# A change to a kernel

A Trainium2 kernel in Tile for eight cores. Each change is traced through the code before it is run; then its result is given, and at the end why.

## The inputs

From the reference program:

~~~python
kernel_name = 'mk_seq_preln_d1_jaxref_r4_71c0b6'
~~~

The reference program's inputs, by name, type and shape, before any split over the cores:

~~~text
L0_attn_X: bfloat16 [8, 512, 256]
L0_attn_Wq: bfloat16 [256, 1024]
L0_attn_Wk: bfloat16 [256, 256]
L0_attn_Wv: bfloat16 [256, 256]
L0_attn_Wo: bfloat16 [1024, 256]
L0_ffn_ln1_g: bfloat16 [256]
L0_ffn_ln1_b: bfloat16 [256]
L0_ffn_w1: bfloat16 [1024, 256]
L0_ffn_b1: bfloat16 [1024]
L0_ffn_ln2_g: bfloat16 [1024]
L0_ffn_ln2_b: bfloat16 [1024]
L0_ffn_w2: bfloat16 [256, 1024]
L0_ffn_b2: bfloat16 [256]
~~~

## The kernel

This version passes the check below.

~~~python
from contextlib import ExitStack
import ml_dtypes
import numpy as np
import concourse.bass as bass
from concourse import mybir
from concourse.libnrt import PhysicalAddress, get_dma_mask_from_physical, logical_to_physical_core_id
BF = mybir.dt.bfloat16
F32 = mybir.dt.float32
ALU = mybir.AluOpType
ACT = mybir.ActivationFunctionType
AX = mybir.AxisListType
ET = mybir.EngineType
NT = 7
QW = 55
KW = 122
EPS = 1e-5
BIG = 1e30
def input_shard_spec():
    return {"L0_attn_X": (("core_a", "core_b", "hbm"), None, None)}
def bcast(ap, dims):
    return bass.AP(tensor=ap.tensor, offset=ap.offset, ap=[ap.ap[0]] + dims)
def kernel(tc, ins, outs):
    nc = tc.nc
    x = ins["L0_attn_X"]
    out = outs[0]
    q = np.arange(64)[:, None]
    k = np.arange(128)[None, :]
    ok0 = k <= q
    ok1 = (k <= q + 64) & ((k < 4) | (k >= q + 1))
    j = k - 4
    ok2 = (j < 0) | ((q <= j) & (j <= q + 63))
    ml = np.stack([np.where(o, 0.0, -BIG) for o in (ok0, ok1, ok2)], 1)
    ml = np.concatenate([ml, ml], 0).astype(ml_dtypes.bfloat16)
    qq = np.arange(512)[:, None]
    kk_ = np.arange(512)[None, :]
    mf = np.where((kk_ <= qq) & ((kk_ < 4) | (kk_ >= qq - 63)), 0.0, -3e38).astype(ml_dtypes.bfloat16)
    ident_d = nc.inline_tensor(np.eye(128).astype(ml_dtypes.bfloat16), name="ident_c")
    ml_d = nc.inline_tensor(ml.reshape(128, 384), name="maskl_c")
    mf_d = nc.inline_tensor(mf, name="maskf_c")
    with (
        tc.sbuf_pool(name="const", bufs=1) as cp,
        tc.sbuf_pool(name="work", bufs=2) as wp,
        tc.psum_pool(name="psum", bufs=1) as pp,
        ExitStack() as es,
    ):
        xt = cp.tile([128, 4, 256], BF, name="xt")
        xv = x[0].rearrange("(i p) d -> p i d", p=128)
        nc.sync.dma_start(out=xt[:, 0:2, :], in_=xv[:, 0:2, :])
        nc.scalar.dma_start(out=xt[:, 2:4, :], in_=xv[:, 2:4, :])
        ident = cp.tile([128, 128], BF, name="ident")
        nc.scalar.dma_start(out=ident[:], in_=ident_d[:, :])
        wk = cp.tile([128, 2, 256], BF, name="wk")
        wv = cp.tile([128, 2, 256], BF, name="wv")
        wq = cp.tile([128, 2, 1024], BF, name="wq")
        nc.scalar.dma_start(out=wk[:], in_=ins["L0_attn_Wk"].rearrange("(k p) n -> p k n", p=128))
        wqv = ins["L0_attn_Wq"].rearrange("(k p) (cc half c d) -> k cc half p c d", p=128, cc=2, half=2, c=4)
        wqd = wq[:].rearrange("p k (cc c half d) -> k cc half p c d", cc=2, half=2, c=4)
        for cc in range(2):
            for half in range(2):
                for kk in range(2):
                    nc.sync.dma_start(out=wqd[kk, cc, half], in_=wqv[kk, cc, half])
        nc.scalar.dma_start(out=wv[:], in_=ins["L0_attn_Wv"].rearrange("(k p) n -> p k n", p=128))
        maskl = cp.tile([128, 3, 128], BF, name="maskl")
        nc.sync.dma_start(out=maskl[:].rearrange("p a b -> p (a b)"), in_=ml_d[:, :])
        pid = nc.gpsimd.partition_id()
        own = cp.tile([128, 512], BF, name="own")
        og = cp.tile([128, 2], BF, name="og")
        nc.gpsimd.dma_start(out=own[:, 0:256], in_=ins["L0_ffn_w1"][bass.ds(pid * 128, 128), :])
        vecs = cp.tile([32, 128], BF, name="vecs")
        nc.vector.memset(vecs[:], 0.0)
        for name, r0, n in (
            ("ln1_g", 0, 2),
            ("ln1_b", 2, 2),
            ("b1", 4, 8),
            ("ln2_g", 12, 8),
            ("ln2_b", 20, 8),
            ("b2", 28, 2),
        ):
            nc.sync.dma_start(
                out=vecs[r0 : r0 + n, :],
                in_=ins["L0_ffn_" + name].rearrange("(n p) -> n p", p=128),
            )
        wo = cp.tile([128, 8, 256], BF, name="wo")
        wov = ins["L0_attn_Wo"].rearrange("(cc half c d) n -> cc half d c n", cc=2, half=2, c=4, d=64)
        for cc in range(2):
            for half in range(2):
                nc.sync.dma_start(
                    out=wo[half * 64 : half * 64 + 64, cc * 4 : cc * 4 + 4, :], in_=wov[cc, half]
                )
        maskf = cp.tile([128, 4, 512], BF, name="maskf")
        nc.sync.dma_start(out=maskf[:], in_=mf_d.rearrange("(i p) n -> p i n", p=128))
        ones = cp.tile([128, 128], BF, name="ones")
        nc.vector.memset(ones[:], 1.0)
        ones32 = cp.tile([128, 128], F32, name="ones32")
        nc.vector.memset(ones32[:], 1.0)
        mhalf = cp.tile([128, 2], F32, name="mhalf")
        nc.vector.memset(mhalf[:], -0.5)
        xT = cp.tile([128, 2, 520], BF, name="xT")
        qT = cp.tile([128, 8, 520], BF, name="qT")
        kp = cp.tile([128, 2, 520], BF, name="kp")
        vn = cp.tile([128, 4, 4, 65], BF, name="vn")
        v = cp.tile([128, 8, 4, 65], BF, name="v")
        rall = cp.tile([128, 9, 2, 4], F32, name="rall")
        w2g = cp.tile([128, 8, 256], BF, name="w2g")
        for t in (xT[:, :, 512:520], qT[:, :, 512:520], kp[:, :, 512:520]):
            nc.vector.memset(t, 0.0)
        for t in (vn[:, :, :, 64:65], rall[:]):
            nc.vector.memset(t, 1.0)
        def warm(n):
            wt = pp.tile([128, 512], F32, name="warm", tag="s", bufs=2)
            for i in range(n):
                nc.tensor.matmul(
                    wt[:], lhsT=ones[:], rhs=bcast(ones[:, 0:1], [[0, 4], [1, 128]]), start=True, stop=True
                )
        wall = cp.tile([128, 8, 772], BF, name="wall")
        mineW = cp.tile([128, 772], BF, name="mineW")
        aall = cp.tile([128, 8, 2], F32, name="aall")
        every = [cp.tile([128, 8, 256], BF, name="every%d" % i) for i in range(4)]
        mine = [cp.tile([128, 256], BF, name="mine%d" % i) for i in range(4)]
        cl = es.enter_context(
            tc.collective(
                replica_groups=[list(range(8))],
                shared_outs=[aall[:], wall[:]] + [e[:] for e in every],
                sems=6,
            )
        )
        st4 = cp.tile([128, 4, 6], F32, name="st4")
        mv4 = cp.tile([128, 4, 2], F32, name="mv4")
        rs4 = cp.tile([128, 4], F32, name="rs4")
        xn = cp.tile([128, 4, 256], BF, name="xn")
        def norm1_stats():
            for h in range(2):
                for i in (2 * h, 2 * h + 1):
                    nc.vector.bn_stats(out=st4[:, i, :], in_=xt[:, i, :])
                for i in (2 * h, 2 * h + 1):
                    nc.vector.bn_aggr(out=mv4[:, i, :], in_=st4[:, i, :])
                rs = rs4[:, 2 * h : 2 * h + 2]
                nc.vector.tensor_scalar(
                    out=rs, in0=mv4[:, 2 * h : 2 * h + 2, 1], scalar1=EPS, scalar2=None, op0=ALU.add
                )
                nc.gpsimd.tensor_tensor(out=rs, in0=rs, in1=mhalf[:], op=ALU.pow)
                if h == 1:
                    nc.gpsimd.dma_start(
                        out=own[:, 256:512].rearrange("p (c h) -> p c h", c=2),
                        in_=ins["L0_ffn_w2"].rearrange("(c p) h -> p c h", p=128)[:, :, bass.ds(pid * 128, 128)],
                    )
        def norm1(h):
            pT = pp.tile([128, 2, 256], BF, name="pT", tag="s", bufs=2)
            for e in range(2):
                i = 2 * h + e
                nc.vector.tensor_scalar(
                    out=xn[:, i, :],
                    in0=xt[:, i, :],
                    scalar1=mv4[:, i, 0:1],
                    scalar2=rs4[:, i : i + 1],
                    op0=ALU.subtract,
                    op1=ALU.mult,
                )
                for c in range(2):
                    nc.tensor.transpose(
                        pT[:, c, e * 128 : e * 128 + 128], xn[:, i, c * 128 : c * 128 + 128], ident[:]
                    )
            dst = xT[:, :, h * 256 : h * 256 + 256]
            if h == 0:
                nc.vector.tensor_copy(out=dst, in_=pT[:])
            else:
                nc.scalar.copy(out=dst, in_=pT[:])
        def queries(h, c):
            pq = pp.tile([128, 2, 256], F32, name="pq", tag="o" if h == 0 and c < 4 else "y", bufs=2)
            for e in range(2):
                for kk in range(2):
                    nc.tensor.matmul(
                        pq[:, e, :],
                        lhsT=wq[:, kk, (c + e) * 128 : (c + e) * 128 + 128],
                        rhs=xT[:, kk, h * 256 : h * 256 + 256],
                        start=kk == 0,
                        stop=kk == 1,
                    )
            dst = qT[:, c : c + 2, h * 256 : h * 256 + 256]
            if h == 1 or c % 4 == 0:
                nc.scalar.copy(out=dst, in_=pq[:])
            else:
                nc.vector.tensor_copy(out=dst, in_=pq[:])
        kA = cp.tile([128, 2, NT, KW], BF, name="kA")
        def keys():
            for cc in range(2):
                pk = pp.tile([128, 512], F32, name="pk", tag="s", bufs=2)
                for kk in range(2):
                    nc.tensor.matmul(
                        pk[:],
                        lhsT=wk[:, kk, cc * 128 : cc * 128 + 128],
                        rhs=xT[:, kk, 0:512],
                        start=kk == 0,
                        stop=kk == 1,
                    )
                if cc == 0:
                    nc.scalar.copy(out=kp[:, cc, 0:512], in_=pk[:])
                else:
                    nc.vector.tensor_copy(out=kp[:, cc, 0:512], in_=pk[:])
            for cc in range(2):
                nc.vector.tensor_copy(out=kA[:, cc, :, 0:4], in_=bcast(kp[:, cc, 0:4], [[0, NT], [1, 4]]))
                nc.vector.tensor_copy(
                    out=kA[:, cc, :, 4:KW], in_=bcast(kp[:, cc, 65:66], [[QW, NT], [1, 118]])
                )
        def vals(t2):
            pv = pp.tile([128, 2, 4, 64], F32, name="pv", tag="o", bufs=2)
            for e in range(2):
                t = t2 * 2 + e
                for kk in range(2):
                    nc.tensor.matmul(
                        pv[:, e, :, :],
                        lhsT=xT[:, kk, t * 128 : t * 128 + 128],
                        rhs=wv[:, kk, :],
                        start=kk == 0,
                        stop=kk == 1,
                    )
            dst = vn[:, t2 * 2 : t2 * 2 + 2, :, 0:64]
            if t2 == 0:
                nc.scalar.copy(out=dst, in_=pv[:])
            else:
                nc.vector.tensor_copy(out=dst, in_=pv[:])
        def windows():
            nc.sync.dma_start(
                out=v[0:4, 1:8].rearrange("p t a b -> p t (a b)"), in_=bcast(vn[0:4, 0], [[0, 7], [1, 260]])
            )
            for t in range(1, 8):
                a = 65 + QW * (t - 1)
                b = min(a + 118, 512)
                m = (a // 128 + 1) * 128
                for lo, hi in ((a, m), (m, b)):
                    if lo < hi:
                        r = 4 + lo - a
                        nc.sync.dma_start(
                            out=v[r : r + hi - lo, t].rearrange("p a b -> p (a b)"),
                            in_=vn[lo % 128 : lo % 128 + hi - lo, lo // 128].rearrange("p a b -> p (a b)"),
                        )
        yT = cp.tile([128, 8, 520], BF, name="yT")
        units = [(0, 0, 64, 0, 64), (0, 1, 128, 64, 64)] + [
            (t, 2, KW - t // 7, 73 + QW * t, QW) for t in range(1, 8)
        ]
        def scores(ui):
            t, mi, nk, q0, nq = units[ui]
            ps = pp.tile([128, 2, 512], F32, name="ps_s", tag="s", bufs=2)
            for half in range(2):
                hs = slice(half * 64, half * 64 + nq)
                nc.tensor.matmul(
                    ps[0:nk, half, 0 : 8 * nq],
                    lhsT=maskl[hs, mi, 0:nk],
                    rhs=bcast(ident[hs, half * 64 : half * 64 + 1], [[0, 8], [1, nq]]),
                    start=True,
                    stop=False,
                )
            for cc in range(2):
                for half in range(2):
                    hs = slice(half * 64, half * 64 + 64)
                    nc.tensor.matmul(
                        ps[0:nk, half, cc * 4 * nq : (cc + 1) * 4 * nq],
                        lhsT=kp[hs, cc, 0:nk] if t == 0 else kA[hs, cc, t - 1, 0:nk],
                        rhs=qT[hs, cc * 4 : cc * 4 + 4, q0 : q0 + nq],
                        start=False,
                        stop=cc == 1,
                    )
            p = wp.tile([128, 2, 512], BF, name="p", bufs=3)
            nc.scalar.activation(
                out=p[0:nk, :, 0 : 8 * nq], in_=ps[0:nk, :, 0 : 8 * nq], func=ACT.Exp, scale=0.125
            )
            return p
        yns = {}
        def values(ui, pm):
            t, mi, nk, q0, nq = units[ui]
            yn = wp.tile([128, 2, 2, 2, 64], BF, name="yn", bufs=4)
            yns[ui] = yn
            pos = []
            if ui >= 7:
                both = pp.tile([128, 2, 512], F32, name="po_s", tag="s", bufs=2)
            for cc in range(2):
                if ui >= 7:
                    po = both[:, cc, 0:260].rearrange("p (a b d) -> p a b d", a=2, b=2)
                else:
                    po = pp.tile([128, 2, 2, 65], F32, name="po", tag="o", bufs=2)
                pos.append(po)
                for half in range(2):
                    for hp in range(2):
                        o = cc * 4 * nq + hp * 2 * nq
                        nc.tensor.matmul(
                            po[0 : 2 * nq, hp, half, :],
                            lhsT=pm[0:nk, half, o : o + 2 * nq],
                            rhs=(v[0:nk, t] if t else vn[0:nk, 0])[:, cc * 2 + half, :],
                            start=True,
                            stop=True,
                        )
            for cc in range(2):
                nc.vector.reciprocal(
                    out=rall[0 : 2 * nq, ui, cc, :].rearrange("p (a b) -> p a b", a=2),
                    in_=pos[cc][0 : 2 * nq, :, :, 64],
                )
            for cc in range(2):
                nc.vector.tensor_tensor(
                    out=yn[0 : 2 * nq, cc].rearrange("p a b d -> p (a b) d"),
                    in0=pos[cc][0 : 2 * nq].rearrange("p a b d -> p (a b) d")[:, :, 0:64],
                    in1=bcast(rall[0 : 2 * nq, ui, cc, :], [[1, 4], [0, 64]]),
                    op=ALU.mult,
                )
        def turn(ui):
            t, mi, nk, q0, nq = units[ui]
            yn = yns[ui]
            py = pp.tile([128, 8 * 64], BF, name="py", tag="y", bufs=2)
            for cc in range(2):
                for hp in range(2):
                    o = (cc * 4 + hp * 2) * nq
                    nc.tensor.transpose(
                        py[:, o : o + 2 * nq],
                        yn[0 : 2 * nq, cc, hp].rearrange("p b d -> p (b d)"),
                        ident[0 : 2 * nq, 0 : 2 * nq],
                    )
            dst = yT[:, :, q0 : q0 + nq]
            pv = py[:, 0 : 8 * nq].rearrange("p (c q) -> p c q", q=nq)
            if ui == 8:
                nc.vector.tensor_copy(out=dst, in_=pv)
            else:
                nc.scalar.copy(out=dst, in_=pv)
        av = cp.tile([128, 2], F32, name="av")
        vc = cp.tile([128, 32], F32, name="vc")
        vcb = cp.tile([128, 32], BF, name="vcb")
        def ternary_sums():
            asum = cp.tile([128, 2], F32, name="asum")
            junk = cp.tile([128, 512], BF, name="junk")
            for i in range(2):
                fs = slice(i * 256, i * 256 + 256)
                nc.vector.scalar_tensor_tensor(
                    out=junk[:, fs],
                    in0=own[:, fs],
                    scalar=-1.0,
                    in1=own[:, fs],
                    op0=ALU.mult,
                    op1=ALU.max,
                    accum_out=asum[:, i : i + 1],
                )
            cl.remote_dma_broadcast_einops(
                aall[:], asum[:], remote_sem=cl.sems[4], repeat="R p f -> S p R f"
            )
            cl.wait_inc(cl.sems[4], 16, acquire=[aall[:]])
        def ternary_weights():
            pa = pp.tile([128, 8, 2], F32, name="pa", tag="y", bufs=2)
            nc.tensor.matmul(
                pa[:].rearrange("p r w -> p (r w)"),
                lhsT=ones32[:],
                rhs=aall[:].rearrange("p r w -> p (r w)"),
                start=True,
                stop=True,
            )
            thr = cp.tile([128, 4], F32, name="thr")
            nc.vector.tensor_reduce(
                out=av[:], in_=pa[:].rearrange("p r w -> p w r"), axis=AX.X, op=ALU.add
            )
            nc.vector.tensor_scalar(
                out=av[:], in0=av[:], scalar1=1.0 / 262144, scalar2=1e-5, op0=ALU.mult, op1=ALU.max
            )
            nc.vector.tensor_scalar(out=thr[:, 0:2], in0=av[:], scalar1=0.5, scalar2=None, op0=ALU.mult)
            nc.vector.tensor_scalar(out=thr[:, 2:4], in0=av[:], scalar1=-0.5, scalar2=None, op0=ALU.mult)
            lo = cp.tile([128, 512], BF, name="lo")
            hi = cp.tile([128, 512], BF, name="hi")
            hls.extend([lo, hi, thr])
        def ternary_split(i):
            lo, hi, thr = hls
            fs = slice(i * 256, i * 256 + 256)
            nc.gpsimd.tensor_scalar(
                out=lo[:, fs], in0=own[:, fs], scalar1=thr[:, 2 + i : 3 + i], scalar2=None, op0=ALU.is_lt
            )
        def ternary_join(i):
            lo, hi, thr = hls
            fs = slice(i * 256, i * 256 + 256)
            nc.vector.scalar_tensor_tensor(
                out=hi[:, fs], in0=own[:, fs], scalar=thr[:, i : i + 1], in1=lo[:, fs], op0=ALU.is_gt, op1=ALU.subtract
            )
        hls = []
        def ternary_turn():
            hi = hls[1]
            pw = pp.tile([128, 512], BF, name="pw", tag="y", bufs=2)
            for c in range(4):
                nc.tensor.transpose(pw[:, c * 128 : c * 128 + 128], hi[:, c * 128 : c * 128 + 128], ident[:])
            nc.scalar.copy(out=mineW[:, 0:512], in_=pw[:])
            ogf = cp.tile([128, 2], F32, name="ogf")
            nc.vector.tensor_scalar(out=ogf[:], in0=og[:], scalar1=av[:, 1:2], scalar2=None, op0=ALU.mult)
            nc.vector.tensor_copy(out=og2[:], in_=ogf[:])
            nc.vector.tensor_scalar(
                out=mineW[:, 512:768], in0=mineW[:, 256:512], scalar1=ogf[:, 0:1], scalar2=None, op0=ALU.mult
            )
        og2 = cp.tile([128, 2], BF, name="og2")
        def ternary_send():
            pcol = pp.tile([128, 2, 2], F32, name="pcol", tag="y", bufs=2)
            for c in range(2):
                nc.tensor.matmul(
                    pcol[:, c, :],
                    lhsT=mineW[:, 256 + c * 128 : 384 + c * 128],
                    rhs=og2[:],
                    start=True,
                    stop=True,
                )
            nc.vector.tensor_copy(out=mineW[:, 768:772], in_=pcol[:].rearrange("p c k -> p (c k)"))
            cl.remote_dma_broadcast_einops(
                wall[:], mineW[:], remote_sem=cl.sems[5], repeat="R p f -> S p R f"
            )
            cl.wait_inc(cl.sems[5], 16, acquire=[wall[:]])
        bfull = cp.tile([128, 256], F32, name="bfull")
        gs = cp.tile([128, 256], F32, name="gs")
        def vectors():
            pvec = pp.tile([128, 32], BF, name="pvec", tag="y", bufs=2)
            nc.tensor.transpose(pvec[:], vecs[:], ident[0:32, 0:32])
            nc.vector.tensor_copy(out=vc[:], in_=pvec[:])
            nc.vector.tensor_copy(out=vcb[:], in_=vc[:])
        cs = cp.tile([128, 4], BF, name="cs")
        def row_sums():
            csf = cp.tile([128, 4], F32, name="csf")
            nc.vector.tensor_reduce(
                out=csf[:], in_=wall[:, :, 768:772].rearrange("p r k -> p k r"), axis=AX.X, op=ALU.add
            )
            cb = csf[:].rearrange("p (c k) -> p c k", k=2)[:, :, 1]
            nc.vector.tensor_tensor(out=cb, in0=cb, in1=vc[:, 28:30], op=ALU.add)
            nc.vector.tensor_copy(out=cs[:], in_=csf[:])
        def rows():
            pgb = pp.tile([128, 2, 256], F32, name="pgb", tag="y", bufs=2)
            for w in range(2):
                for c in range(2):
                    cols = slice(c * 128, c * 128 + 128)
                    nc.tensor.matmul(
                        pgb[:, w, cols],
                        lhsT=bcast(cs[:, c * 2 + w : c * 2 + w + 1], [[0, 128]]),
                        rhs=ident[:],
                        start=True,
                        stop=True,
                    )
            nc.scalar.activation(out=gs[:], in_=pgb[:, 0, :], func=ACT.Copy, scale=1.0 / 1024)
            nc.scalar.copy(out=bfull[:], in_=pgb[:, 1, :])
        def center(eng, jjs):
            for jj in jjs:
                eng.tensor_tensor(
                    out=w2g[:, jj, :], in0=wall[:, jj, 512:768], in1=gs[:], op=ALU.subtract
                )
        yT4 = yT[:, :, 0:512].rearrange("p c (i q) -> p c i q", q=128)
        x2 = cp.tile([128, 4, 256], F32, name="x2")
        zz = cp.tile([128, 4, 256], BF, name="zz")
        hT = cp.tile([128, 2, 512], BF, name="hT")
        uT = cp.tile([128, 8, 4, 129], BF, name="uT")
        nc.vector.memset(uT[:, :, :, 128:129], 1.0)
        pos = {}
        mvs = {}
        def project(i, cs=range(8), into=None):
            if into is not None:
                pos[0] = into
            elif 0 in cs:
                pos[0] = pp.tile([128, 256], F32, name="pw_o", tag="y", bufs=2)
            if 0 in cs:
                nc.tensor.matmul(pos[0][:], lhsT=ident[:], rhs=xt[:, i, :], start=True, stop=False)
            for c in cs:
                nc.tensor.matmul(pos[0][:], lhsT=yT4[:, c, i, :], rhs=wo[:, c, :], start=False, stop=c == 7)
        def stats(i):
            po = pos[0]
            st = wp.tile([128, 6], F32, name="st", bufs=4)
            mv = wp.tile([128, 2], F32, name="mv", bufs=4)
            rs = wp.tile([128, 1], F32, name="rs", bufs=4)
            nc.vector.bn_stats(out=st[:], in_=po[:])
            nc.vector.bn_aggr(out=mv[:], in_=st[:])
            nc.vector.tensor_scalar(
                out=rs[:], in0=mv[:, 1:2], scalar1=1.0 + EPS, scalar2=EPS * EPS, op0=ALU.mult, op1=ALU.add
            )
            nc.gpsimd.tensor_tensor(out=rs[:], in0=rs[:], in1=mhalf[:, 0:1], op=ALU.pow)
            mvs[0] = (mv, rs)
        def keep(i, eng):
            if eng is nc.scalar:
                eng.copy(out=x2[:, i, :], in_=pos[0][:])
            else:
                eng.tensor_copy(out=x2[:, i, :], in_=pos[0][:])
        def standard(i, src, mvr=None):
            mv, rs = mvs[0] if mvr is None else mvr
            nc.vector.tensor_scalar(
                out=zz[:, i, :], in0=src, scalar1=mv[:, 0:1], scalar2=rs[:], op0=ALU.subtract, op1=ALU.mult
            )
        def addb(i):
            nc.gpsimd.tensor_tensor(out=x2[:, i, :], in0=x2[:, i, :], in1=bfull[:], op=ALU.add)
        def turn_hidden(tiles):
            n = len(tiles) * 128
            ts = slice(tiles[0] * 128, tiles[0] * 128 + n)
            for c in range(2):
                pz = pp.tile([128, 256], BF, name="pz", tag="o", bufs=2)
                for e, i in enumerate(tiles):
                    nc.tensor.transpose(
                        pz[:, e * 128 : e * 128 + 128], zz[:, i, c * 128 : c * 128 + 128], ident[:]
                    )
                if c == 0 or tiles[0] == 0:
                    nc.vector.tensor_scalar(
                        out=hT[:, c, ts],
                        in0=pz[:],
                        scalar1=vc[:, c : c + 1],
                        scalar2=vc[:, 2 + c : 3 + c],
                        op0=ALU.mult,
                        op1=ALU.add,
                    )
                else:
                    nc.scalar.activation(
                        out=hT[:, c, ts],
                        in_=pz[:],
                        func=ACT.Identity,
                        scale=vc[:, c : c + 1],
                        bias=vc[:, 2 + c : 3 + c],
                    )
        def gelu_table():
            nc.scalar.activation(out=junk1[:], in_=ones32[0:1, 0:1], func=ACT.Gelu)
        junk1 = cp.tile([1, 1], F32, name="junk1")
        def hidden(tiles, jjs=range(8)):
            n = len(tiles) * 128
            ts = slice(tiles[0] * 128, tiles[0] * 128 + n)
            for jj in jjs:
                pu = pp.tile([128, 256], F32, name="pu", tag="so"[jj % 2] if tiles[0] == 0 else "o", bufs=2)
                for c in range(2):
                    nc.tensor.matmul(
                        pu[:, 0:n],
                        lhsT=wall[:, jj, c * 128 : c * 128 + 128],
                        rhs=hT[:, c, ts],
                        start=c == 0,
                        stop=c == 1,
                    )
                nc.scalar.activation(
                    out=uT[:, jj, tiles[0] : tiles[0] + len(tiles), 0:128],
                    in_=pu[:, 0:n].rearrange("p (e q) -> p e q", q=128),
                    func=ACT.Gelu,
                    scale=av[:, 0:1],
                    bias=vc[:, 4 + jj : 5 + jj],
                )
        def guard():
            ok = cp.tile([128, 72], F32, name="ok")
            cnt = cp.tile([128, 1], F32, name="cnt")
            rf = rall[:].rearrange("p a b c -> p (a b c)")
            nc.vector.tensor_scalar(out=ok[:], in0=rf, scalar1=1e-30, scalar2=None, op0=ALU.is_gt)
            nc.vector.scalar_tensor_tensor(
                out=ok[:], in0=rf, scalar=1e30, in1=ok[:], op0=ALU.is_lt, op1=ALU.mult, accum_out=cnt[:]
            )
            return cnt
        def verdict(cnt):
            bad = cp.tile([1, 1], mybir.dt.int32, name="bad")
            pc = pp.tile([1, 1], F32, name="pc", tag="s", bufs=2)
            nc.tensor.matmul(pc[:], lhsT=cnt[:], rhs=ones32[:, 0:1], start=True, stop=True)
            nc.vector.tensor_scalar(
                out=bad[:], in0=pc[:], scalar1=128 * 72 - 0.5, scalar2=None, op0=ALU.is_lt
            )
            return bad
        def redo(bad, po2):
            flag = nc.values_load(
                bad[0:1, 0:1], engines=[ET.PE, ET.DVE, ET.Activation, ET.Pool, ET.SP], min_val=0, max_val=1
            )
            with tc.If(flag > 0):
                vp = cp.tile([128, 4, 2, 128], BF, name="vp")
                for t in range(4):
                    pv = pp.tile([128, 256], F32, name="pvf", tag="o", bufs=2)
                    for kk in range(2):
                        nc.tensor.matmul(
                            pv[:],
                            lhsT=xT[:, kk, t * 128 : t * 128 + 128],
                            rhs=wv[:, kk, :],
                            start=kk == 0,
                            stop=kk == 1,
                        )
                    nc.vector.tensor_copy(out=vp[:, t].rearrange("p a b -> p (a b)"), in_=pv[:])
                kf = cp.tile([128, 512], BF, name="kf")
                vf = cp.tile([128, 4, 128], BF, name="vf")
                with tc.For_i(0, 2) as cc:
                    nc.vector.tensor_copy(out=kf[:], in_=kp[:, bass.ds(cc, 1), 0:512])
                    nc.vector.tensor_copy(out=vf[:], in_=vp[:, :, bass.ds(cc, 1), :])
                    with tc.For_i(0, 4) as c4:
                        with tc.For_i(0, 4) as i:
                            exact(kf, vf, cc * 4 + c4, i)
                with tc.For_i(0, 2) as i:
                    ii = bass.ds(i, 1)
                    project(ii)
                    stats(ii)
                    keep(ii, nc.vector)
                    standard(ii, x2[:, ii, :])
                project(2, into=po2)
                turn_hidden([0, 1])
                hidden([0, 1], range(4))
        def exact(kf, vf, c, i):
            qf = wp.tile([128, 128], BF, name="qf", bufs=2)
            qv = qT[:, :, 0:512].rearrange("p c (i q) -> p c i q", q=128)
            nc.vector.tensor_copy(out=qf[:], in_=qv[:, bass.ds(c, 1), bass.ds(i, 1), :])
            for half in range(2):
                hs = slice(half * 64, half * 64 + 64)
                ps = pp.tile([128, 512], F32, name="psf", tag="o", bufs=2)
                nc.tensor.matmul(ps[:], lhsT=qf[hs, :], rhs=kf[hs, :], start=True, stop=True)
                sm = wp.tile([128, 512], F32, name="smf", bufs=2)
                mx = wp.tile([128, 4], F32, name="mxf", bufs=2)
                pr = wp.tile([128, 512], BF, name="prf", bufs=2)
                pt = wp.tile([128, 4, 128], BF, name="ptf", bufs=2)
                nc.vector.tensor_tensor(out=sm[:], in0=ps[:], in1=maskf[:, bass.ds(i, 1), :], op=ALU.add)
                nc.vector.tensor_reduce(out=mx[:, 0:1], in_=sm[:], axis=AX.X, op=ALU.max)
                nc.vector.tensor_scalar(
                    out=mx[:, 1:2], in0=mx[:, 0:1], scalar1=-0.125, scalar2=None, op0=ALU.mult
                )
                nc.scalar.activation(
                    out=sm[:], in_=sm[:], func=ACT.Exp, scale=0.125, bias=mx[:, 1:2], accum_out=mx[:, 2:3]
                )
                nc.vector.reciprocal(out=mx[:, 3:4], in_=mx[:, 2:3])
                nc.vector.tensor_scalar(
                    out=pr[:], in0=sm[:], scalar1=mx[:, 3:4], scalar2=None, op0=ALU.mult
                )
                pq = pp.tile([128, 4, 128], BF, name="pqf", tag="s", bufs=2)
                for t in range(4):
                    nc.tensor.transpose(pq[:, t, :], pr[:, t * 128 : t * 128 + 128], ident[:])
                nc.vector.tensor_copy(out=pt[:], in_=pq[:])
                po = pp.tile([128, 128], F32, name="pof", tag="s", bufs=2)
                for t in range(4):
                    nc.tensor.matmul(po[:], lhsT=vf[:, t, :], rhs=pt[:, t, :], start=t == 0, stop=t == 3)
                yv = yT[hs, :, 0:512].rearrange("p c (i q) -> p c i q", q=128)
                nc.vector.tensor_copy(out=yv[:, bass.ds(c, 1), bass.ds(i, 1), :], in_=po[hs, :])
        def final_gram(pg, i, jjs=range(8)):
            for jj in jjs:
                nc.tensor.matmul(
                    pg, lhsT=uT[:, jj, i, 0:128], rhs=uT[:, jj, i, :], start=jj == 0, stop=jj == 7
                )
        def final_out(pf, i, jjs=range(8)):
            for jj in jjs:
                nc.tensor.matmul(
                    pf, lhsT=uT[:, jj, i, 0:128], rhs=w2g[:, jj, :], start=jj == 0, stop=jj == 7
                )
        def final_stats(pgs):
            sc = wp.tile([128, 5, 2], F32, name="sc", bufs=4)
            n = len(pgs)
            for k, pg in enumerate(pgs):
                jk = wp.tile([128, 128], F32, name="jk", bufs=2)
                nc.vector.tensor_scalar(
                    out=sc[:, 1, k : k + 1], in0=pg[:, 128:129], scalar1=1.0 / 1024, scalar2=None, op0=ALU.mult
                )
                nc.vector.scalar_tensor_tensor(
                    out=jk[:],
                    in0=pg[:, 0:128],
                    scalar=1.0 / 1024,
                    in1=ident[:],
                    op0=ALU.mult,
                    op1=ALU.mult,
                    accum_out=sc[:, 0, k : k + 1],
                )
            nc.vector.tensor_tensor(out=sc[:, 2, 0:n], in0=sc[:, 1, 0:n], in1=sc[:, 1, 0:n], op=ALU.mult)
            nc.vector.scalar_tensor_tensor(
                out=sc[:, 3, 0:n], in0=sc[:, 0, 0:n], scalar=EPS, in1=sc[:, 2, 0:n], op0=ALU.add, op1=ALU.subtract
            )
            nc.gpsimd.tensor_tensor(out=sc[:, 4, 0:n], in0=sc[:, 3, 0:n], in1=mhalf[:, 0:n], op=ALU.pow)
            return [sc[:, 4, k : k + 1] for k in range(n)]
        def final_add(pf, rstd, i):
            nc.vector.scalar_tensor_tensor(
                out=mine[i][:], in0=pf, scalar=rstd, in1=x2[:, i, :], op0=ALU.mult, op1=ALU.add
            )
        def send(i):
            ov = out[:, i * 128 : i * 128 + 128, :].rearrange("r p d -> p r d")
            for arm in tc.SwitchCoreId([ET.Pool, ET.SP]):
                lg = arm.logical
                rank = lg % 8
                if rank == 0:
                    n = 0
                    for r in range(1, 8):
                        s = logical_to_physical_core_id(lg + r, arm.node_id_4, trn_type="TRN2")
                        n += bin(get_dma_mask_from_physical(s, arm.pa.phys)).count("1")
                    nc.sync.dma_start(out=ov[:, 0, :], in_=mine[i][:])
                    cl.wait_inc(cl.sems[i], n, acquire=[every[i][:]])
                    nc.sync.dma_start(out=ov[:, 1:8, :], in_=every[i][:, 1:8, :])
                else:
                    dst = PhysicalAddress.from_phys(
                        logical_to_physical_core_id(lg - rank, arm.node_id_4, trn_type="TRN2")
                    )
                    cl.remote_dma(
                        every[i][:, rank, :],
                        mine[i][:],
                        remote_sem=cl.sems[i],
                        pid=dst.pnc,
                        routing_id=dst.rid,
                        dma_engine_mask=get_dma_mask_from_physical(arm.pa.phys, dst.phys),
                    )
        with tc.manual_schedule():
            warm(10)
            norm1_stats()
            for k, name in enumerate(("ln2_g", "ln2_b")):
                nc.gpsimd.dma_start(
                    out=og[:, k : k + 1],
                    in_=ins["L0_ffn_" + name].rearrange("(p o) -> p o", o=1)[bass.ds(pid * 128, 128), :],
                )
            norm1(0)
            queries(0, 0)
            norm1(1)
            queries(0, 2)
            queries(0, 4)
            queries(0, 6)
            ternary_sums()
            keys()
            vals(0)
            ps = {}
            for ui in range(9):
                ps[ui] = scores(ui)
                if ui == 0:
                    vals(1)
                    windows()
                if ui == 1:
                    ternary_weights()
                    ternary_split(0)
                    ternary_split(1)
                if ui < 4:
                    queries(1, ui * 2)
                if ui == 2:
                    vectors()
                    ternary_join(0)
                    ternary_join(1)
                if ui == 3:
                    ternary_turn()
                if ui == 4:
                    ternary_send()
                    project(0, range(4))
                if ui == 5:
                    project(0, range(4, 8))
                if ui == 6:
                    keep(0, nc.scalar)
                if ui == 7:
                    row_sums()
                    project(1)
                    stats(1)
                if ui >= 1:
                    values(ui - 1, ps[ui - 1])
                if ui == 8:
                    rows()
                if ui >= 2:
                    turn(ui - 2)
                if ui == 5:
                    stats(0)
                if ui == 6:
                    standard(0, x2[:, 0, :])
                if ui == 7:
                    keep(1, nc.scalar)
            standard(1, x2[:, 1, :])
            center(nc.gpsimd, range(6))
            values(8, ps[8])
            turn(7)
            gelu_table()
            turn_hidden([0, 1])
            project(2)
            po2 = pos[0]
            cnt = guard()
            turn(8)
            bad = verdict(cnt)
            hidden([0, 1], range(4))
        redo(bad, po2)
        with tc.manual_schedule():
            pos[0] = po2
            stats(2)
            mvr2 = mvs[0]
            keep(2, nc.scalar)
            project(3)
            stats(3)
            hidden([0, 1], [4, 5])
            standard(2, x2[:, 2, :], mvr2)
            standard(3, pos[0][:])
            center(nc.gpsimd, [6, 7])
            hidden([0, 1], range(6, 8))
            pg0 = pp.tile([128, 129], F32, name="pg", tag="y", bufs=2)
            pfg = pp.tile([128, 2, 512], F32, name="pfg", tag="s", bufs=2)
            pf0, pg1 = pfg[:, 0, 0:256], pfg[:, 1, 0:129]
            for jj in range(6):
                final_gram(pg0[:], 0, [jj])
                final_gram(pg1, 1, [jj])
            turn_hidden([2, 3])
            final_gram(pg0[:], 0, [6, 7])
            final_gram(pg1, 1, [6, 7])
            addb(0)
            rstd01 = final_stats([pg0[:], pg1])
            addb(1)
            nc.vector.tensor_tensor(out=x2[:, 3, :], in0=pos[0][:], in1=bfull[:], op=ALU.add)
            hidden([2, 3], [0, 1])
            pf1 = pp.tile([128, 256], F32, name="pf", tag="s", bufs=2)
            final_out(pf0, 0, range(3))
            hidden([2, 3], [2])
            final_out(pf0, 0, range(3, 6))
            hidden([2, 3], [3])
            final_out(pf0, 0, range(6, 8))
            final_add(pf0, rstd01[0], 0)
            send(0)
            hidden([2, 3], [4])
            final_out(pf1[:], 1, range(3))
            hidden([2, 3], [5])
            final_out(pf1[:], 1, range(3, 5))
            hidden([2, 3], [6])
            final_out(pf1[:], 1, range(5, 7))
            hidden([2, 3], [7])
            final_out(pf1[:], 1, [7])
            final_add(pf1[:], rstd01[1], 1)
            addb(2)
            send(1)
            pg2 = pp.tile([128, 129], F32, name="pg", tag="y", bufs=2)
            pg3 = pp.tile([128, 129], F32, name="pg", tag="y", bufs=2)
            pf2 = pp.tile([128, 256], F32, name="pf", tag="s", bufs=2)
            pf3 = pp.tile([128, 256], F32, name="pf", tag="s", bufs=2)
            final_gram(pg2[:], 2)
            rstd2 = final_stats([pg2[:]])
            final_out(pf2[:], 2)
            final_add(pf2[:], rstd2[0], 2)
            send(2)
            final_gram(pg3[:], 3)
            rstd3 = final_stats([pg3[:]])
            final_out(pf3[:], 3)
            final_add(pf3[:], rstd3[0], 3)
            send(3)
~~~

## The check

Each version is built for the chip and then run in the instruction-level simulator with its race detector on. The run must end, and the outputs must be finite and agree with the reference within bounds. A version can fail by a data race, a semaphore race, a deadlock, NaN or inf, wrong values, a read of memory that it has not written, or a refusal by the build. The simulator fills memory that was never written with NaN and refuses most reads of bytes that still belong to an earlier tile. Tile gives a tile its slot at its first write; tiles of one tag take their slots in the order in which the code first writes them, while other ready work may be reordered; a deadlock over slots is found when the kernel is built.

## Change 1, to the kernel above

~~~diff
--- before.py
+++ after.py
@@ -544,7 +544,7 @@
                 out=bad[:], in0=pc[:], scalar1=128 * 72 - 0.5, scalar2=None, op0=ALU.is_lt
             )
             return bad
-        def redo(bad, po2):
+        def redo(bad, p23):
             flag = nc.values_load(
                 bad[0:1, 0:1], engines=[ET.PE, ET.DVE, ET.Activation, ET.Pool, ET.SP], min_val=0, max_val=1
             )
@@ -575,9 +575,10 @@
                     stats(ii)
                     keep(ii, nc.vector)
                     standard(ii, x2[:, ii, :])
-                project(2, into=po2)
+                project(2, into=p23[:, 0, 0:256])
+                project(3, into=p23[:, 1, 0:256])
                 turn_hidden([0, 1])
-                hidden([0, 1], range(4))
+                hidden([0, 1], range(3))
         def exact(kf, vf, c, i):
             qf = wp.tile([128, 128], BF, name="qf", bufs=2)
             qv = qT[:, :, 0:512].rearrange("p c (i q) -> p c i q", q=128)
@@ -602,7 +603,7 @@
                 nc.vector.tensor_scalar(
                     out=pr[:], in0=sm[:], scalar1=mx[:, 3:4], scalar2=None, op0=ALU.mult
                 )
-                pq = pp.tile([128, 4, 128], BF, name="pqf", tag="s", bufs=2)
+                pq = pp.tile([128, 4, 128], BF, name="pqf", tag="y", bufs=2)
                 for t in range(4):
                     nc.tensor.transpose(pq[:, t, :], pr[:, t * 128 : t * 128 + 128], ident[:])
                 nc.vector.tensor_copy(out=pt[:], in_=pq[:])
@@ -737,57 +738,58 @@
             turn(7)
             gelu_table()
             turn_hidden([0, 1])
-            project(2)
-            po2 = pos[0]
+            p23 = pp.tile([128, 2, 512], F32, name="p23", tag="s", bufs=2)
+            po2, po3 = p23[:, 0, 0:256], p23[:, 1, 0:256]
+            project(2, into=po2)
             cnt = guard()
             turn(8)
             bad = verdict(cnt)
-            hidden([0, 1], range(4))
-        redo(bad, po2)
+            hidden([0, 1], range(3))
+            project(3, into=po3)
+        redo(bad, p23)
         with tc.manual_schedule():
             pos[0] = po2
             stats(2)
             mvr2 = mvs[0]
-            keep(2, nc.scalar)
-            project(3)
+            pos[0] = po3
             stats(3)
-            hidden([0, 1], [4, 5])
-            standard(2, x2[:, 2, :], mvr2)
-            standard(3, pos[0][:])
+            hidden([0, 1], range(3, 8))
+            standard(2, po2, mvr2)
+            standard(3, po3)
             center(nc.gpsimd, [6, 7])
-            hidden([0, 1], range(6, 8))
             pg0 = pp.tile([128, 129], F32, name="pg", tag="y", bufs=2)
-            pfg = pp.tile([128, 2, 512], F32, name="pfg", tag="s", bufs=2)
-            pf0, pg1 = pfg[:, 0, 0:256], pfg[:, 1, 0:129]
-            for jj in range(6):
+            pg1 = pp.tile([128, 129], F32, name="pg", tag="y", bufs=2)
+            for jj in range(4):
                 final_gram(pg0[:], 0, [jj])
-                final_gram(pg1, 1, [jj])
+                final_gram(pg1[:], 1, [jj])
             turn_hidden([2, 3])
-            final_gram(pg0[:], 0, [6, 7])
-            final_gram(pg1, 1, [6, 7])
+            final_gram(pg0[:], 0, range(4, 8))
+            final_gram(pg1[:], 1, range(4, 8))
             addb(0)
-            rstd01 = final_stats([pg0[:], pg1])
+            rstd01 = final_stats([pg0[:], pg1[:]])
             addb(1)
-            nc.vector.tensor_tensor(out=x2[:, 3, :], in0=pos[0][:], in1=bfull[:], op=ALU.add)
+            nc.vector.tensor_tensor(out=x2[:, 2, :], in0=po2, in1=bfull[:], op=ALU.add)
+            nc.vector.tensor_tensor(out=x2[:, 3, :], in0=po3, in1=bfull[:], op=ALU.add)
+            pf0 = pp.tile([128, 256], F32, name="pf", tag="s", bufs=2)
+            final_out(pf0[:], 0, range(2))
             hidden([2, 3], [0, 1])
+            final_out(pf0[:], 0, range(2, 4))
+            hidden([2, 3], [2])
+            final_out(pf0[:], 0, range(4, 6))
+            hidden([2, 3], [3])
+            final_out(pf0[:], 0, range(6, 8))
+            final_add(pf0[:], rstd01[0], 0)
+            send(0)
             pf1 = pp.tile([128, 256], F32, name="pf", tag="s", bufs=2)
-            final_out(pf0, 0, range(3))
-            hidden([2, 3], [2])
-            final_out(pf0, 0, range(3, 6))
-            hidden([2, 3], [3])
-            final_out(pf0, 0, range(6, 8))
-            final_add(pf0, rstd01[0], 0)
-            send(0)
             hidden([2, 3], [4])
-            final_out(pf1[:], 1, range(3))
+            final_out(pf1[:], 1, range(2))
             hidden([2, 3], [5])
-            final_out(pf1[:], 1, range(3, 5))
+            final_out(pf1[:], 1, range(2, 4))
             hidden([2, 3], [6])
-            final_out(pf1[:], 1, range(5, 7))
+            final_out(pf1[:], 1, range(4, 6))
             hidden([2, 3], [7])
-            final_out(pf1[:], 1, [7])
+            final_out(pf1[:], 1, range(6, 8))
             final_add(pf1[:], rstd01[1], 1)
-            addb(2)
             send(1)
             pg2 = pp.tile([128, 129], F32, name="pg", tag="y", bufs=2)
             pg3 = pp.tile([128, 129], F32, name="pg", tag="y", bufs=2)
~~~

### Trace

1. The hunks, in order.
- `redo(bad, p23)`: parameter renamed from `po2`.
- Tail of `redo`: `project(2, into=p23[:, 0, 0:256])`, a new `project(3, into=p23[:, 1, 0:256])`, and `hidden([0, 1], range(3))` in place of `range(4)`.
- `exact`: `pqf` moves from tag "s" to tag "y".
- First scheduled block: `p23`, [128, 2, 512] F32, tag "s", holds `po2` and `po3`. Hidden shrinks to jj 0..2, and `project(3, into=po3)` follows.
- Second block: `keep(2)`, `project(3)`, `pfg` and `addb(2)` go. `standard(2)` reads `po2`; `pg1` becomes its own "y" tile; `x2[:, 2, :]` is written by a DVE add; `pf0` is its own "s" tile; the `final_out` ranges are resliced.

2. PSUM space. Tag "s" is sized by `ps_s`, 2 × 512 × 4 = 4096 bytes, two banks; two slots make four banks. Tags "o" and "y" top out at 2048 bytes, so two slots each make two banks. The total is 8 of 8. `p23` is 4096 bytes and fits an "s" slot; `pqf` is 4 × 128 × 2 = 1024 bytes and fits "y"; `pg1` is 516 bytes. No slot grows.

3. Legality of `p23`. `po2` occupies bytes 0..1023 of the slot's first bank, `po3` bytes 2048..3071, the second bank. The Trainium skill's PSUM page says a `first_mm` clears bits over the whole 2 KiB bank it writes and only that bank. The `start=True` of `project(3)` therefore cannot disturb the sum in `po2`. `project` calls `pos[0][:]`, here on an AP; `values` already slices an AP held in `po`, so the indexing form is supported.

4. Can `p23` get its slot? The "s" first writes run: `ps_s` of unit 8, `both` of `values(7)`, `both` of `values(8)`, then `p23`. Unit 8's scores are freed by the Exp; `both` of unit 7 by its reciprocal and multiply. So `both` of unit 8 takes one of these slots and `p23` the other. None of those readers waits on `p23`. It closes.

5. Does holding `p23` starve later "s" tiles in the first block? After it come `pc`, then `pu` for jj=0 and jj=2 ("so"[jj % 2] gives s, o, s). If slots strictly rotated, jj=0 would want the held slot. The original settles that: there `po2` was held in "y" while `turn(8)`, the loop's `pw_o` and `project(3)` also took "y", which strict rotation would have deadlocked. Allocation is from free slots. `pc` is freed by the verdict compare, jj=0 by its Gelu, and jj=2 follows. One slot suffices.

6. Inputs of the moved `project(3, into=po3)`. It reads yT columns 384..511. Unit 6 (t=5) writes 348..402, unit 7 403..457, unit 8 458..512. `turn(6)` is in trip 8, `turn(7)` before gelu_table, `turn(8)` before `verdict`. All are traced before `project(3)`, so Tile orders the PE reads behind the copies. `project(2)` reads 256..383, covered by `turn(6)`. `xt[:, 3, :]` is loaded at the start.

7. The If body. With `p23` holding one "s" slot, `exact` takes `pof` twice per trip on the other: half 0's `pof` is freed by its copy into `yv`, then half 1's is written. `pqf` uses two "y" slots, each freed by the copy to `pt`; `psf` has the two "o" slots. No chain has `pof` of half 0 waiting on half 1. The later loop's `pw_o` is in "y", now free of any long-lived tile. Then `hidden` takes s, o, s again. No cycle forms.

8. Is everything invalidated by a redo rebuilt? yT changes, so both projections are repeated into `p23` with `start=True`. Tiles 0 and 1 are rebuilt in the loop, and uT jj 0..2 by `hidden`. jj 3..7 are computed only after `redo`, from the rewritten hT. Counts agree: 3 + 5 = 8.

9. Second block, statistics. `pos[0] = po2; stats(2)` saves `mvr2`; `pos[0] = po3; stats(3)` replaces `mvs[0]`. `standard(2, po2, mvr2)` and `standard(3, po3)` then use the right pairs. The scalars are in SBUF and only one tensor input is in PSUM.

10. Does dropping `keep(2)` and `addb(2)` leave `x2[:, 2, :]` unwritten? `tensor_tensor(out=x2[:, 2, :], in0=po2, in1=bfull[:])` writes the same sum, before `final_add` for tile 2. One operand is PSUM and one SBUF, so the skill's limit of one PSUM tensor input per VectorE instruction holds. `bfull` comes from `rows()` in the first block. No Pool add remains to apply the bias twice.

11. Slots in the second block. jj 3..7 take o, s, o, s, o: jj=4 and jj=6 share the slot not held by `p23`, each released by its Gelu. `pg0` and `pg1` take both "y" slots; `py` of unit 8 and the loop tiles are done. No other "y" tile is wanted until `pg2`, after `final_stats` reads both. `pz` and hidden for [2, 3] use "o". `pf0` takes the slot jj=6 left, or `p23`'s after the two x2 adds, which depend on no later PE work. `pf1`, `pf2` and `pf3` follow as earlier readers finish.

12. Cross-engine order: PE's `turn_hidden([2, 3])` needs zz from DVE; DVE's `standard` needs the Pool powers; those need DVE statistics of `p23`, already written. DVE `final_stats` needs the grams, which need Gelu jj 3..7 and follow on PE. No loop. The gram ranges 0..3 then 4..7 keep start at 0 and stop at 7 in two separate banks. `final_out` for pf0 is 2+2+2+2, for pf1 likewise; w2g 6 and 7 are centred first in code.

13. Collisions: DVE reads `po2`/`po3` while PE writes "o", "y" and the other "s" slot, different banks. Sends and their semaphores are unchanged in count and order.

14. Weighing: no fault was met. The riskiest new access is the long life of `p23` in tag "s" across the If while `pof` and `pu` need that tag. It closes because each needs one slot and is released by its own copy or Gelu. The forecast is that it passes.

Verdict before the run: it passes the check (chance of passing: 86 in 100).

### Result

The version deadlocked.

~~~text
concourse.bass_interp.DeadlockException: Deadlock detected!
Tile pof_827 (needed by I-769, BassTileLoopBlock from kernel.py::566) is waiting for a slot of tag 's' of pool 'psum' (bufs=2); only 1 of that tag's slots is held (by p23_689), but this control-flow block can't start until as many are free as its body uses.
If the tiles on a line above must be live at the same time, raise bufs= for their tag or give some of them another tag.
Core 0, ins I-857, BassTileLoopBlock from kernel.py::572 deadlocked waiting for instruction I-856, InstTensorCopy from kernel.py::614 to complete in instruction I-857
Core 0, ins I-857, BassTileLoopBlock from kernel.py::572 deadlocked waiting for instruction I-832, InstTensorCopy from kernel.py::614 to complete in instruction I-857
Core 0, ins I-857, BassTileLoopBlock from kernel.py::572 deadlocked waiting for instruction I-798, BassTileBranchHintPlaceholder from kernel.py::570 to start in instruction I-857
Core 0, ins I-857, BassTileLoopBlock from kernel.py::572 deadlocked waiting for instruction I-787, BassTileBranchHintPlaceholder from kernel.py::569 to start in instruction I-857
Core 0, ins I-857, BassTileLoopBlock from kernel.py::572 deadlocked waiting for instruction I-784, BassTileBranchHintPlaceholder from kernel.py::569 to start in instruction I-857
Core 0, ins I-857, BassTileLoopBlock from kernel.py::572 deadlocked waiting for instruction I-773, BassTileBranchHintPlaceholder from kernel.py::566 to start in instruction I-857
Core 0, ins I-857, BassTileLoopBlock from kernel.py::572 deadlocked waiting for instruction I-770, BassTileBranchHintPlaceholder from kernel.py::566 to start in instruction I-857
Core 0, ins I-857, BassTileLoopBlock from kernel.py::572 deadlocked waiting for instruction I-800, BassTileBranchHintPlaceholder from kernel.py::570 to start in instruction I-857
Core 0, ins I
~~~

## Trying a fix

The message says that `pof_827`, needed by loop block I-769 (line 566), waits for tag 's' while `p23_689` holds one of two slots. A control-flow block whose body does not use the tile that already holds a slot starts only when as many slots of that tag are free as its body uses. `exact` writes one `pof` per half, so its body uses two; only one is free. `p23` is first written before `redo` and last read after it, so it cannot be released first. The I-857 lines (572) wait on copies and loop markers, likely behind that block; the last line is cut. The change that set this off is the tag "s" of `p23`; step 7 counted reuse within the body, not room at its start. `pof` must leave "s". Tag "y" is free across the If and can carry `pqf` and `pof` as "s" did before. The tail's `hidden` also takes "s" twice, for jj 0 and 2, and is moved to "o".

~~~diff
--- before.py
+++ after.py
@@ -508,9 +508,9 @@
             nc.scalar.activation(out=junk1[:], in_=ones32[0:1, 0:1], func=ACT.Gelu)
         junk1 = cp.tile([1, 1], F32, name="junk1")
-        def hidden(tiles, jjs=range(8)):
+        def hidden(tiles, jjs=range(8), tags="so"):
             n = len(tiles) * 128
             ts = slice(tiles[0] * 128, tiles[0] * 128 + n)
             for jj in jjs:
-                pu = pp.tile([128, 256], F32, name="pu", tag="so"[jj % 2] if tiles[0] == 0 else "o", bufs=2)
+                pu = pp.tile([128, 256], F32, name="pu", tag=tags[jj % 2] if tiles[0] == 0 else "o", bufs=2)
                 for c in range(2):
                     nc.tensor.matmul(
@@ -579,5 +579,5 @@
                 project(3, into=p23[:, 1, 0:256])
                 turn_hidden([0, 1])
-                hidden([0, 1], range(3))
+                hidden([0, 1], range(3), "oo")
         def exact(kf, vf, c, i):
             qf = wp.tile([128, 128], BF, name="qf", bufs=2)
@@ -608,5 +608,5 @@
                     nc.tensor.transpose(pq[:, t, :], pr[:, t * 128 : t * 128 + 128], ident[:])
                 nc.vector.tensor_copy(out=pt[:], in_=pq[:])
-                po = pp.tile([128, 128], F32, name="pof", tag="s", bufs=2)
+                po = pp.tile([128, 128], F32, name="pof", tag="y", bufs=2)
                 for t in range(4):
                     nc.tensor.matmul(po[:], lhsT=vf[:, t, :], rhs=pt[:, t, :], start=t == 0, stop=t == 3)
~~~

After the patch nothing inside the If takes a new "s" tile, so `p23` blocks no control-flow block. Tags "o" and "y" have no tile live across the If, and their two slots each serve the bodies in turn. PSUM stays at eight banks, since `pof` is 512 bytes and `pu` 1024. The remaining risk is a fault in the second scheduled block that the deadlock hid, chiefly `pf0` waiting on `p23`; its slot order closes when followed by hand. Chance of passing: 88 in 100.

The patched version passed the check.

The run confirms that the patched version builds, ends and agrees with the reference; it was not run on a chip. The patch cures the fault: the If no longer asks for "s". No run tested the `hidden` hunk alone, so its need is not proven. Given up is the alternation of `pu` over "s" and "o" inside the If; `p23` stays in "s" and the rest of the change stands.

## Why change 1 failed

The rule that decides the case comes from the message: a control-flow block like the loop at line 566, whose body does not use the tile that already holds a slot, starts only when as many slots of a tag are free as its body uses. The body of the loop at line 566 uses both "s" slots, one `pof` per half, so the release of half 0's `pof` before half 1's is written did not bring that need down to one.

In the passing kernel `pof` and `pqf` stood in "s" too, but `po2` was held in "y". No "s" tile lived across the If, and the loop's single `pw_o` fitted the other "y" slot.

The build stops while the instructions are being ordered, so no program exists and nothing reaches a chip.

The trace in hindsight. Step 7 went wrong: "`exact` takes `pof` twice per trip on the other: half 0's `pof` is freed by its copy into `yv`, then half 1's is written." It assumed that the slots a loop body uses need to be free only one tile at a time, as in straight-line code. The same step passed `hidden` ("takes s, o, s again. No cycle forms.") on the same kind of reuse; the message names only the loop block, so the run does not show whether `hidden` alone would have failed. Step 14 rested the verdict on it: "each needs one slot".

Step 5's free-slot reasoning holds for the straight-line block but does not carry into the If. The change moved `pqf` off "s" but left `pof` there, and the printed code gave the count to check at the block's entry.

To carry over. When a change makes a tile live across an If or loop that does not itself use it, subtract its slot from that tag's `bufs` and check that what remains covers all the slots the block's body uses, counted together rather than one after another. That count is at most `bufs`: the repaired `exact` makes four "y" tiles per body on two slots and passes.
